# Recommender forward kernel: start-up small products deferred into the table loop, pick rows kept in PSUM, start-up loads and Vector steps reordered

A Trainium2 kernel in raw Bass, reviewed for correctness before it was run.

## The reference

~~~python
import numpy as np
import jax
import jax.numpy as jnp
def _softmax(x, axis=-1):
    return jax.nn.softmax(x, axis=axis)
def _gelu(x):
    return jax.nn.gelu(x, approximate=True)
def _silu(x):
    return jax.nn.silu(x)
def _sigmoid(x):
    return jax.nn.sigmoid(x)
def _layernorm(x, axis=-1, eps=1e-05):
    m = jnp.mean(x, axis=axis, keepdims=True)
    v = jnp.var(x, axis=axis, keepdims=True)
    return (x - m) / jnp.sqrt(v + eps)
def _scatter_add(tgt, idx, src, axis=0):
    return tgt.at[idx].add(src)
def _segment_sum(src, seg, n):
    return jax.ops.segment_sum(src, seg, n)
kernel_name = 'mk_rec_standalone_d1_rec_r8_31b990'
def setup_inputs(seed: int=0):
    np.random.seed(seed)
    _w = jnp.asarray
    def _rec_inputs():
        import jax
        import jax.numpy as jnp
        _rk = jax.random.key(seed)
        r_numerical = 8.7408e-05 + 1.0001 * jax.random.normal(jax.random.fold_in(_rk, 1), (512, 13), jnp.float32)
        r_cat_features = jnp.stack([jax.random.randint(jax.random.fold_in(jax.random.fold_in(_rk, 2), 0), (512,), 2, 6250, jnp.int32), jax.random.randint(jax.random.fold_in(jax.random.fold_in(_rk, 2), 1), (512,), 0, 49998, jnp.int32), jax.random.randint(jax.random.fold_in(jax.random.fold_in(_rk, 2), 2), (512,), 0, 49999, jnp.int32), jax.random.randint(jax.random.fold_in(jax.random.fold_in(_rk, 2), 3), (512,), 0, 6250, jnp.int32), jax.random.randint(jax.random.fold_in(jax.random.fold_in(_rk, 2), 4), (512,), 0, 49999, jnp.int32), jax.random.randint(jax.random.fold_in(jax.random.fold_in(_rk, 2), 5), (512,), 0, 6250, jnp.int32), jax.random.randint(jax.random.fold_in(jax.random.fold_in(_rk, 2), 6), (512,), 0, 6250, jnp.int32), jax.random.randint(jax.random.fold_in(jax.random.fold_in(_rk, 2), 7), (512,), 1, 49998, jnp.int32), jax.random.randint(jax.random.fold_in(jax.random.fold_in(_rk, 2), 8), (512,), 0, 49991, jnp.int32), jax.random.randint(jax.random.fold_in(jax.random.fold_in(_rk, 2), 9), (512,), 0, 49998, jnp.int32), jax.random.randint(jax.random.fold_in(jax.random.fold_in(_rk, 2), 10), (512,), 2, 49999, jnp.int32), jax.random.randint(jax.random.fold_in(jax.random.fold_in(_rk, 2), 11), (512,), 1, 49998, jnp.int32), jax.random.randint(jax.random.fold_in(jax.random.fold_in(_rk, 2), 12), (512,), 0, 6250, jnp.int32), jax.random.randint(jax.random.fold_in(jax.random.fold_in(_rk, 2), 13), (512,), 2, 49998, jnp.int32), jax.random.randint(jax.random.fold_in(jax.random.fold_in(_rk, 2), 14), (512,), 1, 6250, jnp.int32), jax.random.randint(jax.random.fold_in(jax.random.fold_in(_rk, 2), 15), (512,), 0, 49998, jnp.int32), jax.random.randint(jax.random.fold_in(jax.random.fold_in(_rk, 2), 16), (512,), 0, 6250, jnp.int32), jax.random.randint(jax.random.fold_in(jax.random.fold_in(_rk, 2), 17), (512,), 0, 49997, jnp.int32), jax.random.randint(jax.random.fold_in(jax.random.fold_in(_rk, 2), 18), (512,), 1, 6250, jnp.int32), jax.random.randint(jax.random.fold_in(jax.random.fold_in(_rk, 2), 19), (512,), 1, 49996, jnp.int32), jax.random.randint(jax.random.fold_in(jax.random.fold_in(_rk, 2), 20), (512,), 0, 6250, jnp.int32), jax.random.randint(jax.random.fold_in(jax.random.fold_in(_rk, 2), 21), (512,), 2, 49998, jnp.int32), jax.random.randint(jax.random.fold_in(jax.random.fold_in(_rk, 2), 22), (512,), 0, 6250, jnp.int32), jax.random.randint(jax.random.fold_in(jax.random.fold_in(_rk, 2), 23), (512,), 0, 6250, jnp.int32), jax.random.randint(jax.random.fold_in(jax.random.fold_in(_rk, 2), 24), (512,), 2, 6250, jnp.int32), jax.random.randint(jax.random.fold_in(jax.random.fold_in(_rk, 2), 25), (512,), 0, 49999, jnp.int32)], axis=0)
        return (r_numerical, r_cat_features)
    r_numerical, r_cat_features = _rec_inputs()
    def _L0_rec_setup():
        import jax, jax.numpy as jnp
        import numpy as np
        B, T, V, D, NN = (4096, 26, 6250, 128, 13)
        HID = [256, 128, 1]
        def _glorot(key, shape):
            fan_in, fan_out = (shape[0], shape[1])
            std = np.sqrt(2.0 / (fan_in + fan_out))
            return jax.random.normal(key, shape, jnp.float32) * std
        key = jax.random.key(seed)
        ks = jax.random.split(key, 12)
        inp = {}
        inp['numerical'] = jax.random.normal(ks[0], (B, NN), jnp.float32)
        inp['cat_features'] = jax.random.randint(ks[1], (T, B), 0, V, dtype=jnp.int32)
        inp['tables'] = jax.random.normal(ks[2], (T, V, D), jnp.float32) * 0.01
        inp['w_wide'] = _glorot(ks[3], (NN, 1))
        inp['b_wide'] = jax.random.normal(ks[4], (1,), jnp.float32) * np.sqrt(1.0)
        din = NN + T * D
        inp['W1'] = _glorot(ks[5], (din, HID[0]))
        inp['b1'] = jax.random.normal(ks[6], (HID[0],), jnp.float32) * np.sqrt(1.0 / HID[0])
        inp['W2'] = _glorot(ks[7], (HID[0], HID[1]))
        inp['b2'] = jax.random.normal(ks[8], (HID[1],), jnp.float32) * np.sqrt(1.0 / HID[1])
        inp['W3'] = _glorot(ks[9], (HID[1], HID[2]))
        inp['b3'] = jax.random.normal(ks[10], (HID[2],), jnp.float32) * np.sqrt(1.0 / HID[2])
        return inp
    _L0_rec_all = _L0_rec_setup()
    _L0_rec_in = {k: v for k, v in _L0_rec_all.items() if k in ('tables', 'w_wide', 'b_wide', 'W1', 'b1', 'W2', 'b2', 'W3', 'b3')}
    del _L0_rec_all
    return {'r_numerical': r_numerical, 'r_cat_features': r_cat_features, 'L0_rec_tables': _L0_rec_in['tables'], 'L0_rec_w_wide': _L0_rec_in['w_wide'], 'L0_rec_b_wide': _L0_rec_in['b_wide'], 'L0_rec_W1': _L0_rec_in['W1'], 'L0_rec_b1': _L0_rec_in['b1'], 'L0_rec_W2': _L0_rec_in['W2'], 'L0_rec_b2': _L0_rec_in['b2'], 'L0_rec_W3': _L0_rec_in['W3'], 'L0_rec_b3': _L0_rec_in['b3']}
def reference(r_numerical, r_cat_features, L0_rec_tables, L0_rec_w_wide, L0_rec_b_wide, L0_rec_W1, L0_rec_b1, L0_rec_W2, L0_rec_b2, L0_rec_W3, L0_rec_b3):
    import jax
    import jax.numpy as jnp
    def _L0_rec_ref(numerical, cat_features, tables, w_wide, b_wide, W1, b1, W2, b2, W3, b3):
        import jax, jax.numpy as jnp
        import numpy as np
        B, T, V, D, NN = (4096, 26, 6250, 128, 13)
        HID = [256, 128, 1]
        def _glorot(key, shape):
            fan_in, fan_out = (shape[0], shape[1])
            std = np.sqrt(2.0 / (fan_in + fan_out))
            return jax.random.normal(key, shape, jnp.float32) * std
        emb = jax.vmap(lambda tab, idx: tab[idx])(tables, cat_features)
        emb_btd = jnp.transpose(emb, (1, 0, 2))
        wide_num = jax.nn.relu(numerical @ w_wide + b_wide)
        cat_sum = jnp.sum(emb_btd, axis=1)
        linear_output = cat_sum + wide_num
        x = jnp.concatenate([numerical, emb_btd.reshape(numerical.shape[0], T * D)], axis=1)
        x = jax.nn.relu(x @ W1 + b1)
        x = jax.nn.relu(x @ W2 + b2)
        dnn_output = x @ W3 + b3
        return jax.nn.sigmoid(dnn_output + linear_output)
    y = _L0_rec_ref(r_numerical, r_cat_features, L0_rec_tables, L0_rec_w_wide, L0_rec_b_wide, L0_rec_W1, L0_rec_b1, L0_rec_W2, L0_rec_b2, L0_rec_W3, L0_rec_b3)
    return y
_drawn_inputs = setup_inputs
def setup_inputs(seed=0):
    import zlib
    import numpy as np
    out = dict(_drawn_inputs(seed))
    spreads = {}
    factors = {'L0_rec_b1': 3.356, 'L0_rec_b2': 3.5}
    for name, (base, spread) in spreads.items():
        noise = np.random.default_rng([zlib.crc32(name.encode()), seed]).standard_normal(out[name].shape)
        drawn = base * np.exp(spread * noise) if base else spread * noise
        out[name] = jnp.asarray(drawn.astype(out[name].dtype))
    for name, factor in factors.items():
        out[name] = (out[name] * factor).astype(out[name].dtype)
    return out
~~~

## The kernel before

This version passed the check below.

~~~python
from contextlib import ExitStack
import concourse.bass as bass
from concourse import mybir
F32 = mybir.dt.float32
I32 = mybir.dt.int32
U8 = mybir.dt.uint8
ALU = mybir.AluOpType
ACT = mybir.ActivationFunctionType
P = 128
LATE_TABLES = (23, 24)
LATE = len(LATE_TABLES)
SLOTS = 6
BY_SYNC = [(0, 2), (0, 3)]
BY_SCALAR = [(0, 1)]
REGS = 32
ROWS_A_STEP = 4
PICK_TABLE = 12
PICK_RING = 6
PICK_PIECE = 4
W1_CUTS = [0, 2, 8, 17, 26]
def build(nc, num, cat, tables, w_wide, b_wide, W1, b1, W2, b2, W3, b3, out):
    B, NUM = num.shape
    T, V, D = tables.shape
    H1, H2 = W2.shape
    CH = B // P
    KH = H1 // P
    K0 = NUM + 1
    BODY = T - LATE
    TILES = LATE * CH
    ROW = D * 4
    PER = V // P
    REST = V - PER * P
    BLOCKS = PER + 1
    HALF = CH // 2
    HW = HALF * P
    PIECES = PER // PICK_PIECE + 1
    assert 0 < REST <= P and PER % PICK_PIECE == 0
    assert LATE == 2 and B == CH * P and D == P and H2 == P and KH == 2 and T * CH <= P and W1_CUTS[-1] == T
    assert all(t == 0 for t, c in BY_SYNC + BY_SCALAR)
    OTHERS = [t for t in range(1, T) if t not in LATE_TABLES and t != PICK_TABLE]
    PARTS = [(t, q) for t in OTHERS[:-4] for q in range(2)] + [(0, 0)]
    PARTS += [(t, q) for t in OTHERS[-4:-1] for q in range(2)] + [(0, 1)]
    PARTS += [(t, q) for t in OTHERS[-1:] for q in range(2)]
    LAST = len(PARTS)
    assert HALF == 2 and LAST == (BODY - 1) * 2 and PARTS[0][1] == 0 and PARTS[1][1] == 1
    PICK_PARTS = (2, LAST - 8)
    PICK_END = LAST - 7
    def tiles(i):
        t, q = PARTS[i]
        return [(t, q + 2 * j) for j in range(HALF)]
    def blocks(i):
        lo, hi = PICK_PARTS
        return range((i - lo) * BLOCKS // (hi - lo), (i + 1 - lo) * BLOCKS // (hi - lo)) if lo <= i < hi else range(0)
    def rows_apart(t, c):
        return (t, c) in BY_SYNC + BY_SCALAR
    BODY_TILES = [(0, 0)] + [tile for i in range(LAST) for tile in tiles(i) if tile != (0, 0) and not rows_apart(*tile)]
    assert BODY_TILES[1] == (1, 0)
    def part_of(t, c):
        return PARTS.index((t, c % 2))
    def by_pool(i):
        return sum(not rows_apart(t, c) for t, c in tiles(i))
    rows = tables.rearrange("t v d -> (t v) d")
    row_bytes = tables.bitcast(U8).rearrange("t v d -> t (v d)")
    ctx = ExitStack()
    with ctx:
        def sb(name, shape, dt=F32):
            return ctx.enter_context(nc.sbuf_tensor(name, shape, dt))
        def bank(name):
            return ctx.enter_context(nc.psum_tensor(name, [P, 512], F32))
        def sem(name):
            return ctx.enter_context(nc.semaphore(name))
        def chunk(c):
            return slice(c * P, (c + 1) * P)
        def late_turn(n):
            return turn[(LAST + n) % 2][:, 0:P]
        def first_half(k, q):
            return first_layer[k][q][:, 0:HW]
        def first_chunk(k, c):
            return first_layer[k][c % 2][:, chunk(c // 2)]
        def second_chunk(c):
            return first_layer[0][c % 2][:, HW + c // 2 * P:HW + (c // 2 + 1) * P]
        def total_of(c):
            return total[c % 2][:, 0:D]
        def by_halves(ap):
            return ap.rearrange("x (j q p) -> x q j p", j=HALF, q=2)
        def sum_chunk(c):
            return emb_sum[:, c % 2, chunk(c // 2)]
        first_cat = sb("first_cat", [P, 1], I32)
        next_cat = sb("next_cat", [P, 1], I32)
        next_lim = sb("next_lim", [P, 1])
        next_neg = sb("next_neg", [P, 1])
        next_sum = sb("next_sum", [P, 1])
        next_row = sb("next_row", [P, 1], I32)
        first_lim = sb("first_lim", [P, 1])
        first_neg = sb("first_neg", [P, 1])
        first_row = sb("first_row", [P, 1], I32)
        cat_sb = sb("cat_sb", [T * CH, P], I32)
        cat_lim = sb("cat_lim", [T * CH, P])
        cat_neg = sb("cat_neg", [T * CH, P])
        cat_row = sb("cat_row", [T * CH, P])
        cat_byte = sb("cat_byte", [T * CH, P], I32)
        base = sb("base", [P, T, CH], I32)
        row_idx = sb("row_idx", [P, T * CH], I32)
        ident = sb("ident", [P, P])
        w1 = sb("w1", [P, T, H1])
        w1_num = sb("w1_num", [NUM, H1])
        vec_rows = sb("vec_rows", [KH + 2, P])
        vec_cols = sb("vec_cols", [P, KH + 2])
        b1_col, b2_col, w3_col = vec_cols[:, 0:KH], vec_cols[:, KH:KH + 1], vec_cols[:, KH + 1:KH + 2]
        ones = sb("ones", [P, D])
        w3_wide = sb("w3_wide", [P, D])
        w_wide_sb = sb("w_wide_sb", [K0, 1])
        w2 = sb("w2", [P, KH, H2])
        b3_sb = sb("b3_sb", [P, 1])
        table_warm = sb("table_warm", [1, 1])
        num_sb = sb("num_sb", [P, CH, K0])
        num_t = sb("num_t", [K0, B])
        wide = sb("wide", [P, CH])
        emb = sb("emb", [P, T, CH, D])
        emb_t = sb("emb_t", [P, SLOTS, HW])
        emb_sum = sb("emb_sum", [P, 2, HW])
        late_t = sb("late_t", [P, TILES, P])
        h1 = sb("h1", [P, KH, B])
        h2 = sb("h2", [H2, B])
        y = sb("y", [P, CH, D])
        block_rows = sb("block_rows", [P, BLOCKS, D])
        pick_cat = sb("pick_cat", [P, B], I32)
        pick_lim = sb("pick_lim", [P, B])
        pick_neg = sb("pick_neg", [P, B])
        pick_row = sb("pick_row", [P, B])
        row_int = sb("row_int", [P, BLOCKS], I32)
        row_no = sb("row_no", [P, BLOCKS])
        hot = sb("hot", [P, PICK_RING, B])
        pick_t = sb("pick_t", [P, B])
        first_layer = [[bank(f"first_layer{k}_{q}") for q in range(2)] for k in range(KH)]
        turn = [bank(f"turn{i}") for i in range(2)]
        total = [bank(f"total{i}") for i in range(2)]
        idx_bank, num_bank = total
        pick_bank = total[0]
        wide_cols, vec_place = total[0][:, 0:CH], total[1][:, 0:KH + 2]
        first_loaded = sem("first_loaded")
        next_loaded = sem("next_loaded")
        cat_loaded = sem("cat_loaded")
        num_loaded = sem("num_loaded")
        w1_num_loaded = sem("w1_num_loaded")
        small_loaded = sem("small_loaded")
        w1_loaded = [sem(f"w1_loaded{i}") for i in range(len(W1_CUTS) - 1)]
        ident_steps = sem("ident_steps")
        base_ready = sem("base_ready")
        ones_ready = sem("ones_ready")
        vecs_ready = sem("vecs_ready")
        w3_ready = sem("w3_ready")
        first_steps = sem("first_steps")
        next_steps = sem("next_steps")
        cat_steps = sem("cat_steps")
        index_turned = sem("index_turned")
        rows_ready = sem("rows_ready")
        bytes_ready = sem("bytes_ready")
        fetched = {tile: sem(f"fetched{tile[0]}_{tile[1]}") for tile in BY_SYNC + BY_SCALAR}
        pick_cat_loaded = sem("pick_cat_loaded")
        blocks_loaded = [sem(f"blocks_loaded{i}") for i in range(PIECES)]
        row_int_ready = sem("row_int_ready")
        row_no_ready = sem("row_no_ready")
        pick_steps = sem("pick_steps")
        hot_ready = sem("hot_ready")
        hot_used = sem("hot_used")
        pick_copied = sem("pick_copied")
        pick_added = sem("pick_added")
        num_turned = sem("num_turned")
        num_copied = sem("num_copied")
        wide_done = sem("wide_done")
        vecs_turned = sem("vecs_turned")
        wide_ready = sem("wide_ready")
        gathered = [sem(f"gathered{t}_{q}") for t, q in PARTS]
        turned = sem("turned")
        copied = sem("copied")
        added = sem("added")
        used = sem("used")
        late_gathered = [sem(f"late_gathered{n}") for n in range(TILES)]
        late_turned = sem("late_turned")
        late_copied = sem("late_copied")
        late_added = sem("late_added")
        h1_low_done = sem("h1_low_done")
        h1_high_done = sem("h1_high_done")
        h1_low_ready = sem("h1_low_ready")
        h1_high_ready = sem("h1_high_ready")
        h2_done = sem("h2_done")
        h2_ready = sem("h2_ready")
        final_done = sem("final_done")
        y_ready = sem("y_ready")
        stored = sem("stored")
        SMALL = 7
        def load_piece(eng, i):
            lo, hi = i * PICK_PIECE, (i + 1) * PICK_PIECE
            if hi <= PER:
                eng.dma_start(block_rows[:, lo:hi, :],
                              tables[PICK_TABLE, 0:PER * P, :].rearrange("(p j) d -> p j d", j=PER)[:, lo:hi, :]
                              ).then_inc(blocks_loaded[i], 16)
            else:
                eng.dma_start(block_rows[0:REST, PER, :], tables[PICK_TABLE, PER * P:V, :]).then_inc(blocks_loaded[i], 16)
        def load_places(eng, t, c, lo):
            regs = [eng.alloc_register(f"at{c}_{lo + i}") for i in range(REGS)]
            eng.load(regs, cat_byte[t * CH + c:t * CH + c + 1, lo:lo + REGS])
            return regs
        def fetch_row(eng, reg, t, c, b):
            at = eng.snap(reg, donate=True, min_val=0, max_val=(V - 1) * ROW)
            eng.dma_start(emb[b:b + 1, t, c, :].bitcast(U8), row_bytes[t:t + 1, bass.ds(at, ROW)]
                          ).then_inc(fetched[t, c], 16)
        block = ctx.enter_context(nc.Block())
        @block.sync
        def _(sp):
            with nc.allow_non_contiguous_dma(reason="one index for each partition"):
                sp.dma_start(first_cat[:, :], cat[0:1, 0:P].rearrange("a p -> p a")).then_inc(first_loaded, 16)
            for i, loaded in enumerate(w1_loaded):
                lo, hi = W1_CUTS[i], W1_CUTS[i + 1]
                sp.dma_start(w1[:, lo:hi, :], W1[NUM + lo * D:NUM + hi * D, :].rearrange("(t d) n -> d t n", d=D)
                             ).then_inc(loaded, 16)
            sp.wait_ge(bytes_ready, 1)
            for t, c in BY_SYNC:
                for lo in range(0, P, REGS):
                    regs = load_places(sp, t, c, lo)
                    for i in range(REGS):
                        fetch_row(sp, regs[i], t, c, lo + i)
                    del regs
            for c in range(CH):
                sp.wait_ge(y_ready, c + 1)
                sp.dma_start(out[chunk(c), :], y[:, c, :]).then_inc(stored, 16)
            sp.wait_ge(stored, 16 * CH)
        @block.gpsimd
        def _(gp):
            nc.gpsimd.memset(ident[:, :], 0.0).then_inc(ident_steps, 1)
            gp.wait_ge(ident_steps, 1)
            nc.gpsimd.affine_select(out=ident[:, :], in_=ident[:, :], compare_op=ALU.not_equal, fill=1.0,
                                    base=0, pattern=[[-1, P]], channel_multiplier=1).then_inc(ident_steps, 1)
            nc.gpsimd.iota(base[:, :, :], pattern=[[V, T], [0, CH]], base=0,
                           channel_multiplier=0).then_inc(base_ready, 1)
            nc.gpsimd.iota(row_int[:, 0:PER], pattern=[[1, PER]], base=0, channel_multiplier=PER
                           ).then_inc(row_int_ready, 1)
            nc.gpsimd.iota(row_int[:, PER:BLOCKS], pattern=[[1, 1]], base=PER * P, channel_multiplier=1
                           ).then_inc(row_int_ready, 1)
            def gather(t, c, index, landed):
                nc.gpsimd.indirect_dma_start(emb[:, t, c, :], None, rows, bass.IndirectOffsetOnAxis(ap=index, axis=0)
                                             ).then_inc(landed, 16)
            def column(t, c):
                return row_idx[:, t * CH + c:t * CH + c + 1]
            gp.wait_ge(first_steps, 3)
            gather(0, 0, first_row[:, :], gathered[part_of(0, 0)])
            gp.wait_ge(next_steps, 4)
            gather(1, 0, next_row[:, :], gathered[part_of(1, 0)])
            gp.wait_ge(rows_ready, 1)
            for t, c in BODY_TILES[2:]:
                gather(t, c, column(t, c), gathered[part_of(t, c)])
            for n in range(TILES):
                c, g = divmod(n, LATE)
                gather(LATE_TABLES[g], c, column(LATE_TABLES[g], c), late_gathered[n])
        @block.tensor
        def _(pe):
            pe.wait_ge(ident_steps, 2)
            pe.wait_ge(cat_steps, 3)
            nc.tensor.transpose(idx_bank[:, 0:T * CH], cat_row[:, :],
                                ident[0:T * CH, 0:T * CH]).then_inc(index_turned, 1)
            pe.wait_ge(num_loaded, 16)
            pe.wait_ge(ones_ready, 1)
            for c in range(CH):
                mm = nc.tensor.transpose(num_bank[0:K0, chunk(c)], num_sb[:, c, :], ident[:, :])
            mm.then_inc(num_turned, 1)
            pe.wait_ge(num_copied, 1)
            pe.wait_ge(w1_num_loaded, 16)
            for q in range(2):
                cols = by_halves(num_t[0:NUM, :])[:, q, :, :]
                for k in range(KH):
                    nc.tensor.matmul(first_half(k, q), w1_num[:, chunk(k)], cols, start=True, stop=True)
            pe.wait_ge(small_loaded, 16 * SMALL)
            for c in range(CH):
                mm = nc.tensor.matmul(wide_cols[:, c:c + 1], num_t[:, chunk(c)], w_wide_sb[:, :],
                                      start=True, stop=True)
            mm.then_inc(wide_done, 1)
            nc.tensor.transpose(vec_place, vec_rows[:, :],
                                ident[0:KH + 2, 0:KH + 2]).then_inc(vecs_turned, 1)
            def turn_part(i):
                if by_pool(i):
                    pe.wait_ge(gathered[i], 16 * by_pool(i))
                if i >= 2:
                    pe.wait_ge(added, i - 1)
                for j, (t, c) in enumerate(tiles(i)):
                    if (t, c) in fetched:
                        pe.wait_ge(fetched[t, c], 16 * P)
                    mm = nc.tensor.transpose(turn[i % 2][:, chunk(j)], emb[:, t, c, :], ident[:, :])
                mm.then_inc(turned, 1)
            def wait_w1(t, seen=set()):
                part = max(i for i, lo in enumerate(W1_CUTS) if lo <= t)
                if part not in seen:
                    pe.wait_ge(w1_loaded[part], 16)
                    seen.add(part)
            def sum_part(i):
                t, q = PARTS[i]
                wait_w1(t)
                pe.wait_ge(copied, i + 1)
                for k in range(KH):
                    mm = nc.tensor.matmul(first_half(k, q), w1[:, t, chunk(k)], emb_t[:, i % SLOTS, :],
                                          start=False, stop=False, skip_group_check=True)
                mm.then_inc(used, 1)
            def pick_block(j):
                if j % PICK_PIECE == 0:
                    pe.wait_ge(blocks_loaded[j // PICK_PIECE], 16)
                pe.wait_ge(hot_ready, j + 1)
                n = P if j < PER else REST
                mm = nc.tensor.matmul(pick_bank[:, :], block_rows[0:n, j, :], hot[0:n, j % PICK_RING, :],
                                      start=(j == 0), stop=(j == PER))
                mm.then_inc(hot_used, 1)
            def sum_picked():
                pe.wait_ge(pick_copied, 1)
                wait_w1(PICK_TABLE)
                for q in range(2):
                    for k in range(KH):
                        nc.tensor.matmul(first_half(k, q), w1[:, PICK_TABLE, chunk(k)], by_halves(pick_t[:, :])[:, q, :, :],
                                         start=False, stop=False, skip_group_check=True)
            turn_part(0)
            for i in range(LAST):
                if i + 1 < LAST:
                    turn_part(i + 1)
                for j in blocks(i):
                    pick_block(j)
                if i + 1 < LAST:
                    sum_part(i)
                if i == PICK_END:
                    sum_picked()
            def turn_tile(n):
                c, g = divmod(n, LATE)
                pe.wait_ge(late_gathered[n], 16)
                if n < 2:
                    pe.wait_ge(added, LAST - 1 + n)
                else:
                    pe.wait_ge(late_added, n - 1)
                nc.tensor.transpose(late_turn(n), emb[:, LATE_TABLES[g], c, :], ident[:, :]
                                    ).then_inc(late_turned, 1)
            def sum_tile(n):
                c, g = divmod(n, LATE)
                pe.wait_ge(late_copied, n + 1)
                if c >= 2:
                    pe.wait_ge(h2_ready, c - 1)
                for k, done in enumerate([h1_low_done, h1_high_done]):
                    mm = nc.tensor.matmul(first_chunk(k, c), w1[:, LATE_TABLES[g], chunk(k)], late_t[:, n, :],
                                          start=False, stop=False, skip_group_check=True)
                    if g == LATE - 1:
                        mm.then_inc(done, 1)
            def begin_total(c):
                pe.wait_ge(late_added, (c + 1) * LATE)
                if c >= 2:
                    pe.wait_ge(y_ready, c - 1)
                nc.tensor.matmul(total_of(c), sum_chunk(c), ident[:, :], start=True, stop=False, skip_group_check=True)
            def layer2(c):
                for k, ready in enumerate([h1_low_ready, h1_high_ready]):
                    pe.wait_ge(ready, c + 1)
                    mm = nc.tensor.matmul(second_chunk(c), w2[:, k, :], h1[:, k, chunk(c)],
                                          start=False, stop=False, skip_group_check=True)
                mm.then_inc(h2_done, 1)
            def layer3(c):
                pe.wait_ge(h2_ready, c + 1)
                if c == 0:
                    pe.wait_ge(w3_ready, 1)
                nc.tensor.matmul(total_of(c), h2[:, chunk(c)], w3_wide[:, :],
                                 start=False, stop=True, skip_group_check=True).then_inc(final_done, 1)
            for c in range(CH):
                n = c * LATE
                turn_tile(n)
                if c == 0:
                    sum_part(LAST - 1)
                else:
                    sum_tile(n - 1)
                if c >= 2:
                    layer3(c - 2)
                sum_tile(n)
                turn_tile(n + 1)
                if c >= 1:
                    layer2(c - 1)
                if 1 <= c < CH - 1:
                    begin_total(c - 1)
            sum_tile(TILES - 1)
            begin_total(CH - 2)
            layer3(CH - 2)
            layer2(CH - 1)
            begin_total(CH - 1)
            layer3(CH - 1)
        @block.vector
        def _(dve):
            nc.vector.memset(num_sb[:, :, NUM:K0], 1.0).then_inc(ones_ready, 1)
            nc.vector.memset(ones[:, :], 1.0).then_inc(ones_ready, 1)
            dve.wait_ge(first_loaded, 16)
            nc.vector.tensor_scalar(first_lim[:, :], first_cat[:, :], float(-V), float(V - 1), ALU.max, ALU.min
                                    ).then_inc(first_steps, 1)
            nc.vector.tensor_scalar(first_neg[:, :], first_cat[:, :], 0.0, float(V), ALU.is_lt, ALU.mult
                                    ).then_inc(first_steps, 1)
            dve.wait_ge(first_steps, 2)
            nc.vector.tensor_tensor(first_row[:, :], first_neg[:, :], first_lim[:, :], ALU.add
                                    ).then_inc(first_steps, 1)
            dve.wait_ge(cat_loaded, 16)
            nc.vector.tensor_scalar(cat_lim[:, :], cat_sb[:, :], float(-V), float(V - 1), ALU.max, ALU.min
                                    ).then_inc(cat_steps, 1)
            nc.vector.tensor_scalar(cat_neg[:, :], cat_sb[:, :], 0.0, float(V), ALU.is_lt, ALU.mult
                                    ).then_inc(cat_steps, 1)
            dve.wait_ge(cat_steps, 2)
            nc.vector.tensor_tensor(cat_row[:, :], cat_neg[:, :], cat_lim[:, :], ALU.add).then_inc(cat_steps, 1)
            dve.wait_ge(next_loaded, 16)
            nc.vector.tensor_scalar(next_lim[:, :], next_cat[:, :], float(-V), float(V - 1), ALU.max, ALU.min
                                    ).then_inc(next_steps, 1)
            nc.vector.tensor_scalar(next_neg[:, :], next_cat[:, :], 0.0, float(V), ALU.is_lt, ALU.mult
                                    ).then_inc(next_steps, 1)
            dve.wait_ge(next_steps, 2)
            nc.vector.tensor_tensor(next_sum[:, :], next_neg[:, :], next_lim[:, :], ALU.add).then_inc(next_steps, 1)
            dve.wait_ge(next_steps, 3)
            nc.vector.tensor_scalar(next_row[:, :], next_sum[:, :], float(V), None, ALU.add).then_inc(next_steps, 1)
            dve.wait_ge(base_ready, 1)
            dve.wait_ge(index_turned, 1)
            nc.vector.tensor_tensor(row_idx[:, :], idx_bank[:, 0:T * CH], base[:, :, :].rearrange("p t c -> p (t c)"),
                                    ALU.add).then_inc(rows_ready, 1)
            nc.vector.tensor_scalar(cat_byte[:, :], cat_row[:, :], float(ROW), None, ALU.mult).then_inc(bytes_ready, 1)
            dve.wait_ge(num_turned, 1)
            nc.vector.tensor_copy(num_t[:, :], num_bank[0:K0, :]).then_inc(num_copied, 1)
            dve.wait_ge(wide_done, 1)
            dve.wait_ge(small_loaded, 16 * SMALL)
            nc.vector.tensor_scalar(wide[:, :], wide_cols, 0.0, b3_sb[:, 0:1], ALU.max, ALU.add
                                    ).then_inc(wide_ready, 1)
            dve.wait_ge(vecs_turned, 1)
            nc.vector.tensor_copy(vec_cols[:, :], vec_place).then_inc(vecs_ready, 1)
            dve.wait_ge(vecs_ready, 1)
            dve.wait_ge(ones_ready, 2)
            nc.vector.tensor_scalar(w3_wide[:, :], ones[:, :], w3_col, None, ALU.mult).then_inc(w3_ready, 1)
            dve.wait_ge(row_int_ready, 2)
            nc.vector.tensor_copy(row_no[:, :], row_int[:, :]).then_inc(row_no_ready, 1)
            dve.wait_ge(pick_cat_loaded, 16)
            nc.vector.tensor_scalar(pick_lim[:, :], pick_cat[:, :], float(-V), float(V - 1), ALU.max, ALU.min
                                    ).then_inc(pick_steps, 1)
            dve.wait_ge(pick_steps, 1)
            nc.vector.tensor_scalar(pick_neg[:, :], pick_lim[:, :], 0.0, float(V), ALU.is_lt, ALU.mult
                                    ).then_inc(pick_steps, 1)
            dve.wait_ge(pick_steps, 2)
            nc.vector.tensor_tensor(pick_row[:, :], pick_neg[:, :], pick_lim[:, :], ALU.add).then_inc(pick_steps, 1)
            dve.wait_ge(pick_steps, 3)
            dve.wait_ge(row_no_ready, 1)
            def hot_block(j):
                if j >= PICK_RING:
                    dve.wait_ge(hot_used, j - PICK_RING + 1)
                nc.vector.tensor_scalar(hot[:, j % PICK_RING, :], pick_row[:, :], row_no[:, j:j + 1], None, ALU.is_equal
                                        ).then_inc(hot_ready, 1)
            for j in blocks(PICK_PARTS[0]):
                hot_block(j)
            for i, (_, q) in enumerate(PARTS):
                dve.wait_ge(copied, i + 1)
                if i < 2:
                    nc.vector.tensor_copy(emb_sum[:, q, :], turn[i][:, 0:HW]).then_inc(added, 1)
                else:
                    dve.wait_ge(added, i)
                    if i > PICK_END:
                        dve.wait_ge(pick_added, 2)
                    nc.vector.tensor_tensor(emb_sum[:, q, :], turn[i % 2][:, 0:HW], emb_sum[:, q, :], ALU.add
                                            ).then_inc(added, 1)
                if i >= PICK_PARTS[0]:
                    for j in blocks(i + 1):
                        hot_block(j)
                if i == PICK_END:
                    dve.wait_ge(pick_copied, 1)
                    dve.wait_ge(added, i + 1)
                    for q in range(2):
                        sums = emb_sum[:, q, :].rearrange("d (j p) -> d j p", j=HALF)
                        nc.vector.tensor_tensor(sums, by_halves(pick_bank[:, :])[:, q, :, :], sums, ALU.add
                                                ).then_inc(pick_added, 1)
            def relu_h1_high(c):
                dve.wait_ge(h1_high_done, c + 1)
                nc.vector.tensor_scalar(h1[:, 1, chunk(c)], first_chunk(1, c), b1_col[:, 1:2], 0.0,
                                        ALU.add, ALU.max).then_inc(h1_high_ready, 1)
            def relu_h2(c):
                dve.wait_ge(h2_done, c + 1)
                nc.vector.tensor_scalar(h2[:, chunk(c)], second_chunk(c), b2_col, 0.0, ALU.add, ALU.max
                                        ).then_inc(h2_ready, 1)
            def add_tile(n):
                c, g = divmod(n, LATE)
                dve.wait_ge(late_copied, n + 1)
                if n == 0:
                    dve.wait_ge(added, LAST)
                else:
                    dve.wait_ge(late_added, n)
                nc.vector.tensor_tensor(sum_chunk(c), late_turn(n), sum_chunk(c), ALU.add).then_inc(late_added, 1)
            for c in range(CH):
                add_tile(c * LATE)
                if c >= 1:
                    relu_h1_high(c - 1)
                add_tile(c * LATE + 1)
                if c >= 1:
                    relu_h2(c - 1)
            relu_h1_high(CH - 1)
            relu_h2(CH - 1)
        @block.scalar
        def _(act):
            act.dma_start(cat_sb[:, :], cat.rearrange("t (c p) -> (t c) p", p=P)).then_inc(cat_loaded, 16)
            with nc.allow_non_contiguous_dma(reason="one index for each partition"):
                act.dma_start(next_cat[:, :], cat[1:2, 0:P].rearrange("a p -> p a")).then_inc(next_loaded, 16)
            act.wait_ge(ones_ready, 1)
            act.dma_start(num_sb[:, :, 0:NUM], num.rearrange("(c p) k -> p c k", p=P)).then_inc(num_loaded, 16)
            act.dma_start(w1_num[:, :], W1[0:NUM, :]).then_inc(w1_num_loaded, 16)
            act.dma_start(w_wide_sb[0:NUM, :], w_wide).then_inc(small_loaded, 16)
            act.dma_start(w_wide_sb[NUM:K0, :], b_wide.unsqueeze(0)).then_inc(small_loaded, 16)
            act.dma_start(b3_sb[:, :], b3.partition_broadcast(P)).then_inc(small_loaded, 16)
            act.dma_start(vec_rows[0:KH, :], b1.rearrange("(k p) -> k p", p=P)).then_inc(small_loaded, 16)
            act.dma_start(vec_rows[KH:KH + 1, :], b2.unsqueeze(0)).then_inc(small_loaded, 16)
            act.dma_start(vec_rows[KH + 1:KH + 2, :], W3.rearrange("p a -> a p")).then_inc(small_loaded, 16)
            act.dma_start(w2[:, :, :], W2.rearrange("(k p) n -> p k n", p=P)).then_inc(small_loaded, 16)
            act.dma_start(pick_cat[:, :], cat[PICK_TABLE, :].partition_broadcast(P)).then_inc(pick_cat_loaded, 16)
            act.wait_ge(ident_steps, 2)
            nc.scalar.activation(table_warm[:, :], ident[0:1, 0:1], ACT.Sigmoid)
            act.wait_ge(bytes_ready, 1)
            places = [(t, c, b) for t, c in BY_SCALAR for b in range(P)]
            regs = []
            for i in range(LAST):
                act.wait_ge(turned, i + 1)
                if i >= SLOTS:
                    act.wait_ge(used, i - SLOTS + 1)
                nc.scalar.copy(emb_t[:, i % SLOTS, :], turn[i % 2][:, 0:HW]).then_inc(copied, 1)
                if i == PICK_PARTS[1] - 1:
                    act.wait_ge(hot_used, BLOCKS)
                    nc.scalar.copy(pick_t[:, :], pick_bank[:, :]).then_inc(pick_copied, 1)
                if i < PIECES:
                    load_piece(act, i)
                for t, c, b in places[i * ROWS_A_STEP:(i + 1) * ROWS_A_STEP]:
                    if b % REGS == 0:
                        regs = load_places(act, t, c, b)
                    fetch_row(act, regs.pop(0), t, c, b)
            def copy_tile(n):
                act.wait_ge(late_turned, n + 1)
                nc.scalar.copy(late_t[:, n, :], late_turn(n)).then_inc(late_copied, 1)
            def relu_h1_low(c):
                act.wait_ge(h1_low_done, c + 1)
                nc.scalar.activation(h1[:, 0, chunk(c)], first_chunk(0, c), ACT.Relu,
                                     bias=b1_col[:, 0:1]).then_inc(h1_low_ready, 1)
            def squash(c):
                act.wait_ge(final_done, c + 1)
                nc.scalar.activation(y[:, c, :], total_of(c), ACT.Sigmoid,
                                     bias=wide[:, c:c + 1]).then_inc(y_ready, 1)
            act.wait_ge(vecs_ready, 1)
            act.wait_ge(wide_ready, 1)
            for c in range(CH):
                copy_tile(c * LATE)
                if c >= 1:
                    relu_h1_low(c - 1)
                if c >= 3:
                    squash(c - 3)
                copy_tile(c * LATE + 1)
            relu_h1_low(CH - 1)
            for c in range(CH - 3, CH):
                squash(c)
_NAMES = ["r_numerical", "r_cat_features", "L0_rec_tables", "L0_rec_w_wide", "L0_rec_b_wide", "L0_rec_W1",
          "L0_rec_b1", "L0_rec_W2", "L0_rec_b2", "L0_rec_W3", "L0_rec_b3"]
def kernel(**inputs):
    import numpy as np
    import concourse.bacc as bacc
    from concourse import mybir
    from concourse.bass_utils import run_bass_kernel_spmd
    nc = bacc.Bacc("TRN2", target_bir_lowering=False, num_devices=1)
    arrays, args = {}, []
    for name in _NAMES:
        a = np.ascontiguousarray(inputs[name])
        arrays[f"in_{name}"] = a
        args.append(nc.dram_tensor(f"in_{name}", a.shape, mybir.dt.from_np(a.dtype), kind="ExternalInput").ap())
    shape = (inputs["r_numerical"].shape[0], inputs["L0_rec_tables"].shape[2])
    args.append(nc.dram_tensor("out", shape, mybir.dt.float32, kind="ExternalOutput").ap())
    build(nc, *args)
    result = run_bass_kernel_spmd(nc, [arrays], core_ids=[0])
    return result.results[0]["out"]
~~~

## The change

The change shortens the path to the first gathers and embedding transposes. The wide-layer product, the bias and W3 transpose and the Vector steps that read them move from start-up into the table loop, just before the one-hot pick of table 12 begins. Those small results now share `total[0]`, so `total[1]` is free to hold `pick_row` in PSUM for the one-hot compares. The second index column loads on the sync queue, the next-index arithmetic runs between the cat steps, and the sync queue waits for the last late gather before it stores.

~~~diff
--- before.py
+++ after.py
@@ -126,19 +126,18 @@
         block_rows = sb("block_rows", [P, BLOCKS, D])
         pick_cat = sb("pick_cat", [P, B], I32)
         pick_lim = sb("pick_lim", [P, B])
         pick_neg = sb("pick_neg", [P, B])
-        pick_row = sb("pick_row", [P, B])
         row_int = sb("row_int", [P, BLOCKS], I32)
         row_no = sb("row_no", [P, BLOCKS])
         hot = sb("hot", [P, PICK_RING, B])
         pick_t = sb("pick_t", [P, B])
         first_layer = [[bank(f"first_layer{k}_{q}") for q in range(2)] for k in range(KH)]
         turn = [bank(f"turn{i}") for i in range(2)]
         total = [bank(f"total{i}") for i in range(2)]
         idx_bank, num_bank = total
-        pick_bank = total[0]
-        wide_cols, vec_place = total[0][:, 0:CH], total[1][:, 0:KH + 2]
+        pick_bank, pick_row = total
+        wide_cols, vec_place = total[0][:, 0:CH], total[0][:, CH:CH + KH + 2]
         first_loaded = sem("first_loaded")
         next_loaded = sem("next_loaded")
         cat_loaded = sem("cat_loaded")
         num_loaded = sem("num_loaded")
@@ -210,8 +209,9 @@
         @block.sync
         def _(sp):
             with nc.allow_non_contiguous_dma(reason="one index for each partition"):
                 sp.dma_start(first_cat[:, :], cat[0:1, 0:P].rearrange("a p -> p a")).then_inc(first_loaded, 16)
+                sp.dma_start(next_cat[:, :], cat[1:2, 0:P].rearrange("a p -> p a")).then_inc(next_loaded, 16)
             for i, loaded in enumerate(w1_loaded):
                 lo, hi = W1_CUTS[i], W1_CUTS[i + 1]
                 sp.dma_start(w1[:, lo:hi, :], W1[NUM + lo * D:NUM + hi * D, :].rearrange("(t d) n -> d t n", d=D)
                              ).then_inc(loaded, 16)
@@ -221,8 +221,9 @@
                     regs = load_places(sp, t, c, lo)
                     for i in range(REGS):
                         fetch_row(sp, regs[i], t, c, lo + i)
                     del regs
+            sp.wait_ge(late_gathered[TILES - 1], 16)
             for c in range(CH):
                 sp.wait_ge(y_ready, c + 1)
                 sp.dma_start(out[chunk(c), :], y[:, c, :]).then_inc(stored, 16)
             sp.wait_ge(stored, 16 * CH)
@@ -269,15 +270,8 @@
             for q in range(2):
                 cols = by_halves(num_t[0:NUM, :])[:, q, :, :]
                 for k in range(KH):
                     nc.tensor.matmul(first_half(k, q), w1_num[:, chunk(k)], cols, start=True, stop=True)
-            pe.wait_ge(small_loaded, 16 * SMALL)
-            for c in range(CH):
-                mm = nc.tensor.matmul(wide_cols[:, c:c + 1], num_t[:, chunk(c)], w_wide_sb[:, :],
-                                      start=True, stop=True)
-            mm.then_inc(wide_done, 1)
-            nc.tensor.transpose(vec_place, vec_rows[:, :],
-                                ident[0:KH + 2, 0:KH + 2]).then_inc(vecs_turned, 1)
             def turn_part(i):
                 if by_pool(i):
                     pe.wait_ge(gathered[i], 16 * by_pool(i))
                 if i >= 2:
@@ -314,16 +308,26 @@
                 for q in range(2):
                     for k in range(KH):
                         nc.tensor.matmul(first_half(k, q), w1[:, PICK_TABLE, chunk(k)], by_halves(pick_t[:, :])[:, q, :, :],
                                          start=False, stop=False, skip_group_check=True)
+            def small_products():
+                pe.wait_ge(small_loaded, 16 * SMALL)
+                for c in range(CH):
+                    mm = nc.tensor.matmul(wide_cols[:, c:c + 1], num_t[:, chunk(c)], w_wide_sb[:, :],
+                                          start=True, stop=True)
+                mm.then_inc(wide_done, 1)
+                nc.tensor.transpose(vec_place, vec_rows[:, :],
+                                    ident[0:KH + 2, 0:KH + 2]).then_inc(vecs_turned, 1)
             turn_part(0)
             for i in range(LAST):
                 if i + 1 < LAST:
                     turn_part(i + 1)
                 for j in blocks(i):
                     pick_block(j)
                 if i + 1 < LAST:
                     sum_part(i)
+                if i == PICK_PARTS[0] - 1:
+                    small_products()
                 if i == PICK_END:
                     sum_picked()
             def turn_tile(n):
                 c, g = divmod(n, LATE)
@@ -398,15 +402,15 @@
             nc.vector.tensor_scalar(cat_lim[:, :], cat_sb[:, :], float(-V), float(V - 1), ALU.max, ALU.min
                                     ).then_inc(cat_steps, 1)
             nc.vector.tensor_scalar(cat_neg[:, :], cat_sb[:, :], 0.0, float(V), ALU.is_lt, ALU.mult
                                     ).then_inc(cat_steps, 1)
-            dve.wait_ge(cat_steps, 2)
-            nc.vector.tensor_tensor(cat_row[:, :], cat_neg[:, :], cat_lim[:, :], ALU.add).then_inc(cat_steps, 1)
             dve.wait_ge(next_loaded, 16)
             nc.vector.tensor_scalar(next_lim[:, :], next_cat[:, :], float(-V), float(V - 1), ALU.max, ALU.min
                                     ).then_inc(next_steps, 1)
             nc.vector.tensor_scalar(next_neg[:, :], next_cat[:, :], 0.0, float(V), ALU.is_lt, ALU.mult
                                     ).then_inc(next_steps, 1)
+            dve.wait_ge(cat_steps, 2)
+            nc.vector.tensor_tensor(cat_row[:, :], cat_neg[:, :], cat_lim[:, :], ALU.add).then_inc(cat_steps, 1)
             dve.wait_ge(next_steps, 2)
             nc.vector.tensor_tensor(next_sum[:, :], next_neg[:, :], next_lim[:, :], ALU.add).then_inc(next_steps, 1)
             dve.wait_ge(next_steps, 3)
             nc.vector.tensor_scalar(next_row[:, :], next_sum[:, :], float(V), None, ALU.add).then_inc(next_steps, 1)
@@ -416,17 +420,8 @@
                                     ALU.add).then_inc(rows_ready, 1)
             nc.vector.tensor_scalar(cat_byte[:, :], cat_row[:, :], float(ROW), None, ALU.mult).then_inc(bytes_ready, 1)
             dve.wait_ge(num_turned, 1)
             nc.vector.tensor_copy(num_t[:, :], num_bank[0:K0, :]).then_inc(num_copied, 1)
-            dve.wait_ge(wide_done, 1)
-            dve.wait_ge(small_loaded, 16 * SMALL)
-            nc.vector.tensor_scalar(wide[:, :], wide_cols, 0.0, b3_sb[:, 0:1], ALU.max, ALU.add
-                                    ).then_inc(wide_ready, 1)
-            dve.wait_ge(vecs_turned, 1)
-            nc.vector.tensor_copy(vec_cols[:, :], vec_place).then_inc(vecs_ready, 1)
-            dve.wait_ge(vecs_ready, 1)
-            dve.wait_ge(ones_ready, 2)
-            nc.vector.tensor_scalar(w3_wide[:, :], ones[:, :], w3_col, None, ALU.mult).then_inc(w3_ready, 1)
             dve.wait_ge(row_int_ready, 2)
             nc.vector.tensor_copy(row_no[:, :], row_int[:, :]).then_inc(row_no_ready, 1)
             dve.wait_ge(pick_cat_loaded, 16)
             nc.vector.tensor_scalar(pick_lim[:, :], pick_cat[:, :], float(-V), float(V - 1), ALU.max, ALU.min
@@ -442,8 +437,18 @@
                 if j >= PICK_RING:
                     dve.wait_ge(hot_used, j - PICK_RING + 1)
                 nc.vector.tensor_scalar(hot[:, j % PICK_RING, :], pick_row[:, :], row_no[:, j:j + 1], None, ALU.is_equal
                                         ).then_inc(hot_ready, 1)
+            def small_steps():
+                dve.wait_ge(wide_done, 1)
+                dve.wait_ge(vecs_turned, 1)
+                dve.wait_ge(small_loaded, 16 * SMALL)
+                nc.vector.tensor_scalar(wide[:, :], wide_cols, 0.0, b3_sb[:, 0:1], ALU.max, ALU.add
+                                        ).then_inc(wide_ready, 1)
+                nc.vector.tensor_copy(vec_cols[:, :], vec_place).then_inc(vecs_ready, 1)
+                dve.wait_ge(vecs_ready, 1)
+                dve.wait_ge(ones_ready, 2)
+                nc.vector.tensor_scalar(w3_wide[:, :], ones[:, :], w3_col, None, ALU.mult).then_inc(w3_ready, 1)
             for j in blocks(PICK_PARTS[0]):
                 hot_block(j)
             for i, (_, q) in enumerate(PARTS):
                 dve.wait_ge(copied, i + 1)
@@ -454,8 +459,10 @@
                     if i > PICK_END:
                         dve.wait_ge(pick_added, 2)
                     nc.vector.tensor_tensor(emb_sum[:, q, :], turn[i % 2][:, 0:HW], emb_sum[:, q, :], ALU.add
                                             ).then_inc(added, 1)
+                if i == PICK_PARTS[0] - 1:
+                    small_steps()
                 if i >= PICK_PARTS[0]:
                     for j in blocks(i + 1):
                         hot_block(j)
                 if i == PICK_END:
@@ -492,10 +499,8 @@
             relu_h2(CH - 1)
         @block.scalar
         def _(act):
             act.dma_start(cat_sb[:, :], cat.rearrange("t (c p) -> (t c) p", p=P)).then_inc(cat_loaded, 16)
-            with nc.allow_non_contiguous_dma(reason="one index for each partition"):
-                act.dma_start(next_cat[:, :], cat[1:2, 0:P].rearrange("a p -> p a")).then_inc(next_loaded, 16)
             act.wait_ge(ones_ready, 1)
             act.dma_start(num_sb[:, :, 0:NUM], num.rearrange("(c p) k -> p c k", p=P)).then_inc(num_loaded, 16)
             act.dma_start(w1_num[:, :], W1[0:NUM, :]).then_inc(w1_num_loaded, 16)
             act.dma_start(w_wide_sb[0:NUM, :], w_wide).then_inc(small_loaded, 16)
~~~

## The check

The check is the build for the chip, then a run in the instruction-level simulator with its race detector on. The run must end, and the outputs must be finite and agree with the reference within bounds. The ways it can end:

A. it passes
B. a data race: two accesses to the same memory (SBUF, PSUM or DRAM) that nothing orders, a PSUM bank conflict among them
C. a semaphore race: a wait that different increments can meet, or an increment or clear that is not ordered with a wait and can change what the wait sees
D. deadlock or hang: instructions wait on each other for ever, whether the build finds the cycle, the simulator stops, or the run times out
E. NaN or inf turns up in an output or on the way
F. wrong values: finite, but they differ from the reference by more than the check allows
G. a read of memory that was never written or still holds another tile's data, or an access out of bounds
H. the build refuses the kernel: no space, an operand or instruction that the hardware rules do not allow, or a check of the builder such as low-precision accumulation
I. the chip stops the program with an error

## The review, before the run

Constants: CH=4, T=26, LAST=46, PER=48, REST=106, BLOCKS=49, PICK_PARTS=(2, 38), PICK_END=39. `blocks(0)` and `blocks(1)` are empty, `blocks(2)`={0} and `blocks(3)`={1}.

**`total[0]` (idx_bank, wide_cols, vec_place, pick_bank).** This is the riskiest buffer, so its handovers around the small products are checked.
- Index transpose to small products: Vector reads `idx_bank` for `row_idx` before its `num_t` copy. PE passes `pe.wait_ge(num_copied, 1)` before writing `wide_cols`. Safe.
- Small products to Vector: `small_steps` waits `wide_done` and `vecs_turned` before its first read. The transpose therefore cannot collide with the read of `wide_cols`, although both now share a bank. Safe.
- Small-step reads to the first pick matmul: PE runs `small_products()` at the end of i=1. At i=2 it runs `turn_part(3)` and then `pick_block(0)`, whose `start=True` matmul writes all 512 columns of `total[0]`.
  - `turn_part(3)` waits `gathered[3]` and `added >= 2`. The second `added` comes from Vector's part-1 copy, which stands before `small_steps()` in that same trip.
  - `pick_block(0)` waits `blocks_loaded[0]`, issued by ScalarE in its trip 0, and `hot_ready >= 1`.
  - `hot_block(0)` is issued by `for j in blocks(PICK_PARTS[0]): hot_block(j)`, ahead of the Vector loop and so also ahead of `small_steps()`.
  - The next Vector increments, `added`=3 and `hot_ready`=2, follow `small_steps`, but PE requires neither before `pick_block(0)`.
  - `wide_ready`, `vecs_ready` and `w3_ready` are awaited by ScalarE after its loop and by PE in `layer3`, all far too late.

Nothing therefore orders Vector's reads of `wide_cols` and `vec_place` before PE overwrites columns 0 to 7. In the old code those reads preceded `hot_block(0)` in Vector order, so `hot_ready >= 1` covered them. The move lost that edge.

In time, the wait for `gathered[3]`, two gathers, probably hides the overlap, so values may come out right. It is still an unordered write after read. It is also a possible PE-write against Vector-read on one bank, which the Trainium skill's PSUM page describes as a collision that the hardware does not arbitrate.

**`total[1]` (num_bank, pick_row).**
- Vector copies `num_bank` after `num_turned`. It writes `pick_row` later in its own stream, past the waits on `pick_steps` 1 and 2.
- `hot_block` reads come after `pick_steps >= 3`.
- PE next touches the bank in `begin_total(1)`, after `pick_block(48)` waited `hot_ready >= 49`. Safe.
- fp32 Vector writes to PSUM are legal, and each compare takes one PSUM tensor plus an SBUF scalar. Safe.

**Semaphore counts.**
- `next_loaded` still gets one increment of 16, now from sync.
- `cat_steps` reaches 3 and `next_steps` reaches 4, with each own-engine wait on earlier increments.
- `wide_done`, `vecs_turned`, `wide_ready`, `vecs_ready` and `w3_ready` are each raised once.
- `small_loaded` still reaches 16*7. The added sync wait on `late_gathered[7]` reaches 16. Safe.

**Deadlock.** PE reaches `small_products` after `copied >= 2`, which needs `turned >= 2`. Vector reaches `small_steps` after the same `copied >= 2`. PE's `turn_part(2)` before it needs `gathered[2]` and `added >= 1`. There is no cycle.

**Later consumers.** ScalarE waits `vecs_ready` and `wide_ready` before the ReLU and sigmoid. `layer3(0)` waits `w3_ready`. Vector waits `vecs_ready` itself before using `w3_col` and later `b1_col` and `b2_col`. Safe.

**Accumulation.** Each small product uses `start=True`, and no accumulation group is open in `total[0]` then. `pick_block(0)` begins the group that follows. The first-layer groups are in other banks. Safe.

**Shapes, layout and numerics.** `vec_place` is columns 4 to 7 and disjoint from `wide_cols`. All 128 partitions of `pick_row` are written. Row numbers below 6250 are exact in fp32.

**Least trust:** the handover of `total[0]` from `small_steps()` to `pick_block(0)`. A detector that credits a wait only with the increments it needs will report it. One that merges everything raised so far could miss it, because PE may see `added`=3 by then.

Chances: A 0.19, B 0.73, C 0.01, D 0.02, E 0.01, F 0.02, G 0.01, H 0.01, I 0.00.

Forecast: B

## The result

The version failed with a data race.

~~~text
PsumBankConflict: PSUM bank conflict (core 0): DVE READ(total0) and the earlier PE WRITE(total0) both use PSUM bank 6, partitions 0-31, and nothing orders them: the earlier instruction is PE instruction #27 and engine DVE is only synchronized with PE instructions through #24. Two engines may not access one 2048-byte PSUM bank within the same 32-partition quadrant at the same time, reads included and whether or not their bytes overlap (here partitions 0-127 on PE and 0-127 on DVE): the bank is one single-ported RAM per partition and the hardware does not arbitrate. On trn2 the NEFF runs to completion and NRT reports TRAINIUM_NC_ERROR_TYPE_PSUM_COLLISION (NRT_EXEC_COMPLETED_WITH_ERR, code 1004), a colliding read can return corrupted data and a colliding Activation or DVE write is mostly dropped; measured for every pairing of a PE write, an Activation read or write and a DVE read or write in one block, clean across quadrants and across banks. Order the two with a semaphore wait, or put them on different banks. (neuron-cc's scheduler fences such pairs, in a pass concourse does not run; Tile serializes the accesses to each PSUM bank.)
Prior Instruction I-683 :  PE Matmult wait:S[hot_ready]>=1 out=[dt.float32@total0_set:[[512, 128], [1, 512]]] in=[dt.float32@hot_set:[[3072, 128], [1, 512]], dt.float32@block_rows_set:[[6272, 128], [1, 128]]] start_tensor_calc=True stop_tensor_calc=False tile_size=(128, 128) tile_position=(0, 0)  update:S[hot_used]++1
Current Instruction I-1234 : DVE TensorScalarPtr wait:S[small_loaded]>=112 out=[dt.float32@wide_set:[[4, 128], [1, 4]]] in=[dt.float32@total0_set:[[512, 128], [1, 4]], 0, dt.float32@b3_sb_set:[[1, 128], [1, 1]]] op0=AluOpType.max reverse0=False op1=AluOpType.add reverse1=False apply_transpose=False is_tensor_scalar_addr=False is_scalar_tensor_tensor=False is_tensor_tensor_scan=False negate_second_output=False  update:S[wide_ready]++1
~~~

## The repair

A later version passed the same check. Against the failing version:

~~~diff
--- before.py
+++ after.py
@@ -295,6 +295,8 @@
                                           start=False, stop=False, skip_group_check=True)
                 mm.then_inc(used, 1)
             def pick_block(j):
+                if j == 0:
+                    pe.wait_ge(vecs_ready, 1)
                 if j % PICK_PIECE == 0:
                     pe.wait_ge(blocks_loaded[j // PICK_PIECE], 16)
                 pe.wait_ge(hot_ready, j + 1)
~~~

## Why

The fault is the handover of `total[0]` from the small results to the table-12 pick. `pick_bank`, `wide_cols` and `vec_place` are all views of `total[0]`. The change moves the reads of `wide_cols` and `vec_place` into `small_steps()`, which Vector runs at `if i == PICK_PARTS[0] - 1:`, that is, in trip 1. The permit for the pick is issued earlier: `for j in blocks(PICK_PARTS[0]): hot_block(j)` stands before the Vector loop and raises `hot_ready` to 1.

On PE, `pick_block(0)` comes in trip 2, because `blocks(0)` and `blocks(1)` are empty and `blocks(2)` is {0}. Before it, PE has waited for `added` at 2 in `turn_part(3)`, then for `blocks_loaded[0]` and for `hot_ready` at 1. The second `added` comes from Vector's part-1 copy, just ahead of `small_steps()`. The first `hot_ready` comes from before the loop. Neither says anything about the reads that follow. The matmul then writes all 512 columns of the bank with `start=(j == 0)`.

The tool's numbers can be counted out:

| PE work | Instructions |
|---|---|
| Index transpose | 1 |
| Four `num_sb` transposes | 2 to 5 |
| Four `w1_num` matmuls | 6 to 9 |
| `turn_part(0)`, `turn_part(1)` | 10 to 13 |
| `sum_part(0)` | 14, 15 |
| `turn_part(2)`, `sum_part(1)` | 16 to 19 |
| `small_products()` | 20 to 24 |
| `turn_part(3)` | 25, 26 |
| `pick_block(0)` | 27 |

Number 24 is the transpose that raises `vecs_turned`, the latest PE instruction Vector had waited for. Number 27 is the matmul the tool prints with `wait:S[hot_ready]>=1`. The Vector instruction is the `tensor_scalar` that writes `wide`. The tool calls it a bank conflict, but the bytes overlap as well: columns 0 to 3 lie inside the 512 written.

The version before had the same `wide_cols` and `pick_bank` in `total[0]`. Its reads stood ahead of `hot_block(0)` in Vector's order, so the `hot_ready` wait covered them. Deferring the reads took that cover away. Moving `vec_place` from `total[1]`, where `pick_row` now lives, put a second unguarded read into the same bank.

The repair adds `if j == 0:` with `pe.wait_ge(vecs_ready, 1)` in `pick_block`. `vecs_ready` is raised by `tensor_copy(vec_cols[:, :], vec_place)`, Vector's last read of the small results in `total[0]`. The `wide` read precedes it on Vector's in-order queue, so one wait covers both. This is a real ordering edge and not a silenced check. It makes no cycle: what `small_steps()` waits for from PE, `wide_done` and `vecs_turned`, is issued before `pick_block(0)`.

The repair leaves alone the sync-queue load of `next_cat`, the reordered cat and next steps, the sync wait on `late_gathered[TILES - 1]` and `pick_row` in PSUM. The repaired version passed with all of them, so none of them fails the check on its own.

The message prints no times, so how close the two accesses were is not settled. The run stopped there, so what the values would have been is not settled either. Issuing `hot_block(0)` after `small_steps()` should also restore the edge; not run.

## On a chip

Yes, it could do harm, depending on timing that is not shown. By the Trainium skill's PSUM page, a TensorE write and a VectorE read on one bank and quadrant at the same time raise `PSUM_COLLISION`, end the run with status 1004 and can give the reader wrong data. By the code, even without an exact overlap, a matmul that lands first replaces the wide products and the bias and W3 columns with pick products.

## The review in hindsight

The review named the fault and the letter. The deciding step was to place each permit PE holds against the reads on Vector's own stream: `hot_block(0)` is issued "ahead of the Vector loop and so also ahead of `small_steps()`", and the increments that do follow, "`added`=3 and `hot_ready`=2", are not required before `pick_block(0)`. It also compared this with the old order and saw which wait had covered the reads.

One remark has no support in the code. It said the wait for `gathered[3]` "probably hides the overlap, so values may come out right". No line supports that: the gathers run on their own queue and may already have landed when PE gets there. The tool lists the PE matmul as the earlier access, so in the order it followed the wait did not keep the matmul behind the read; no times are printed. The aside about a detector that might miss the race because PE could see `added` at 3 was a hedge that this order did not bear out. The forecast was B despite both.

## What to carry to other kernels

When reads of a shared PSUM bank are moved later in an engine's stream, find every semaphore wait that released the bank to its next writer and check that at least one of the increments it needs still comes after the last read. A wait that never named the reads may have covered them only by program order, and moving the reads can remove that cover without changing any wait. Guard the first write of the new owner with the semaphore that the old owner's last read raises, and count by whole bank, not only by columns.
